# Rescheduling the Vector engine's gate work of the attention phase into the layer-norm waits of the next batch

A Trainium2 kernel in raw Bass, reviewed for correctness before it was run.

## The reference

~~~python
import numpy as np
import jax
import jax.numpy as jnp
def _softmax(x, axis=-1):
    return jax.nn.softmax(x, axis=axis)
def _gelu(x):
    return jax.nn.gelu(x, approximate=True)
def _silu(x):
    return jax.nn.silu(x)
def _sigmoid(x):
    return jax.nn.sigmoid(x)
def _layernorm(x, axis=-1, eps=1e-05):
    m = jnp.mean(x, axis=axis, keepdims=True)
    v = jnp.var(x, axis=axis, keepdims=True)
    return (x - m) / jnp.sqrt(v + eps)
def _scatter_add(tgt, idx, src, axis=0):
    return tgt.at[idx].add(src)
def _segment_sum(src, seg, n):
    return jax.ops.segment_sum(src, seg, n)
kernel_name = 'mk_audio_tower_d1_tok_audfeat1024_r4_abd26c'
def setup_inputs(seed: int=0):
    np.random.seed(seed)
    _w = jnp.asarray
    def _rec_inputs():
        import jax
        import jax.numpy as jnp
        _rk = jax.random.key(seed)
        x = -0.000125008 + 0.999885 * jax.random.normal(jax.random.fold_in(_rk, 1), (16, 2048, 64), jnp.float32)
        return x
    x = _rec_inputs()
    def _L0_tok_setup():
        import jax, jax.numpy as jnp
        import numpy as np
        PATCH_LEN = 16
        STRIDE = 8
        D_MODEL = 256
        INPUT_DIM = 64
        B, L = (64, 2048)
        PATCH_DIM = INPUT_DIM * PATCH_LEN
        EPS = 1e-05
        def _patchify(x):
            n_patches = (L - PATCH_LEN) // STRIDE + 1
            starts = jnp.arange(n_patches) * STRIDE
            idx = starts[:, None] + jnp.arange(PATCH_LEN)
            patches = x[:, idx, :]
            patches = jnp.transpose(patches, (0, 1, 3, 2))
            return patches.reshape(x.shape[0], n_patches, PATCH_DIM)
        key = jax.random.key(seed)
        k1, k2, k3 = jax.random.split(key, 3)
        x = jax.random.normal(k1, (B, L, INPUT_DIM), dtype=jnp.float32)
        W = jax.random.normal(k2, (PATCH_DIM, D_MODEL), dtype=jnp.float32) / np.sqrt(PATCH_DIM)
        b = jnp.zeros((D_MODEL,), dtype=jnp.float32)
        gamma = jnp.ones((PATCH_DIM,), dtype=jnp.float32)
        beta = jnp.zeros((PATCH_DIM,), dtype=jnp.float32)
        return {'x': x, 'W': W, 'b': b, 'gamma': gamma, 'beta': beta}
    _L0_tok_all = _L0_tok_setup()
    _L0_tok_in = {k: v for k, v in _L0_tok_all.items() if k in ('W', 'b', 'gamma', 'beta')}
    del _L0_tok_all
    def _L0_attn_setup():
        import jax, jax.numpy as jnp
        import numpy as np
        import math
        B, S, D, H, DH = (4, 512, 256, 8, 64)
        SCALE = 1.0 / math.sqrt(DH)
        EPS = 1e-08
        def _xavier(key, shape, gain):
            std = gain * np.sqrt(2.0 / (shape[0] + shape[1]))
            return (jax.random.normal(key, shape, jnp.float32) * std).astype(jnp.float32)
        def _stable_lse(a, b):
            m = jnp.maximum(a, b)
            return m + jnp.log1p(jnp.exp(-jnp.abs(a - b)))
        key = jax.random.key(seed)
        ks = jax.random.split(key, 7)
        return {'x': jax.random.normal(ks[0], (B, S, D), jnp.float32), 'W_q': _xavier(ks[1], (H * DH, D), 0.1), 'W_k': _xavier(ks[2], (H * DH, D), 0.1), 'W_v': _xavier(ks[3], (D, D), 1.0), 'W_alpha_w': jax.random.normal(ks[4], (H * DH, D), jnp.float32) * 0.01, 'W_alpha_b': jnp.ones((H * DH,), jnp.float32), 'W_o': _xavier(ks[5], (D, D), 0.1)}
    _L0_attn_all = _L0_attn_setup()
    _L0_attn_in = {k: v for k, v in _L0_attn_all.items() if k in ('W_q', 'W_k', 'W_v', 'W_alpha_w', 'W_alpha_b', 'W_o')}
    del _L0_attn_all
    def _L0_ffn_setup():
        import jax, jax.numpy as jnp
        import numpy as np
        B, T, E, C, H, G = (2, 512, 8, 256, 512, 16)
        key = jax.random.key(seed)
        ks = jax.random.split(key, 7)
        return {'hidden_states': jax.random.normal(ks[0], (B, T, C), jnp.float32), 'w_red': jax.random.normal(ks[1], (C, G), jnp.float32) * 0.02, 'wg': jax.random.normal(ks[2], (E, G), jnp.float32), 'W1': jax.random.normal(ks[3], (E, C, H), jnp.float32) * 0.02, 'b1': jax.random.normal(ks[4], (E, H), jnp.float32) * 0.02, 'W2': jax.random.normal(ks[5], (E, H, C), jnp.float32) * 0.02, 'b2': jax.random.normal(ks[6], (E, C), jnp.float32) * 0.02}
    _L0_ffn_all = _L0_ffn_setup()
    _L0_ffn_in = {k: v for k, v in _L0_ffn_all.items() if k in ('w_red', 'wg', 'W1', 'b1', 'W2', 'b2')}
    del _L0_ffn_all
    return {'x': x, 'L0_tok_W': _L0_tok_in['W'], 'L0_tok_b': _L0_tok_in['b'], 'L0_tok_gamma': _L0_tok_in['gamma'], 'L0_tok_beta': _L0_tok_in['beta'], 'L0_attn_W_q': _L0_attn_in['W_q'], 'L0_attn_W_k': _L0_attn_in['W_k'], 'L0_attn_W_v': _L0_attn_in['W_v'], 'L0_attn_W_alpha_w': _L0_attn_in['W_alpha_w'], 'L0_attn_W_alpha_b': _L0_attn_in['W_alpha_b'], 'L0_attn_W_o': _L0_attn_in['W_o'], 'L0_ffn_w_red': _L0_ffn_in['w_red'], 'L0_ffn_wg': _L0_ffn_in['wg'], 'L0_ffn_W1': _L0_ffn_in['W1'], 'L0_ffn_b1': _L0_ffn_in['b1'], 'L0_ffn_W2': _L0_ffn_in['W2'], 'L0_ffn_b2': _L0_ffn_in['b2']}
def reference(x, L0_tok_W, L0_tok_b, L0_tok_gamma, L0_tok_beta, L0_attn_W_q, L0_attn_W_k, L0_attn_W_v, L0_attn_W_alpha_w, L0_attn_W_alpha_b, L0_attn_W_o, L0_ffn_w_red, L0_ffn_wg, L0_ffn_W1, L0_ffn_b1, L0_ffn_W2, L0_ffn_b2):
    import jax
    import jax.numpy as jnp
    def _L0_tok_ref(x, W, b, gamma, beta):
        import jax, jax.numpy as jnp
        import numpy as np
        PATCH_LEN = 16
        STRIDE = 8
        D_MODEL = 256
        INPUT_DIM = 64
        B, L = (64, 2048)
        PATCH_DIM = INPUT_DIM * PATCH_LEN
        EPS = 1e-05
        def _patchify(x):
            n_patches = (L - PATCH_LEN) // STRIDE + 1
            starts = jnp.arange(n_patches) * STRIDE
            idx = starts[:, None] + jnp.arange(PATCH_LEN)
            patches = x[:, idx, :]
            patches = jnp.transpose(patches, (0, 1, 3, 2))
            return patches.reshape(x.shape[0], n_patches, PATCH_DIM)
        p = _patchify(x)
        mu = jnp.mean(p, axis=-1, keepdims=True)
        var = jnp.mean(jnp.square(p - mu), axis=-1, keepdims=True)
        p_norm = (p - mu) * jax.lax.rsqrt(var + EPS) * gamma + beta
        return jnp.einsum('bnk,kd->bnd', p_norm, W) + b
    def _L0_attn_ref(x, W_q, W_k, W_v, W_alpha_w, W_alpha_b, W_o):
        import jax, jax.numpy as jnp
        import numpy as np
        import math
        B, S, D, H, DH = (4, 512, 256, 8, 64)
        SCALE = 1.0 / math.sqrt(DH)
        EPS = 1e-08
        def _xavier(key, shape, gain):
            std = gain * np.sqrt(2.0 / (shape[0] + shape[1]))
            return (jax.random.normal(key, shape, jnp.float32) * std).astype(jnp.float32)
        def _stable_lse(a, b):
            m = jnp.maximum(a, b)
            return m + jnp.log1p(jnp.exp(-jnp.abs(a - b)))
        Bx, Sx, _ = x.shape
        q = (x @ W_q.T).reshape(Bx, Sx, H, DH)
        k = (x @ W_k.T).reshape(Bx, Sx, H, DH)
        v = x @ W_v.T
        b = (q * k).sum(-1) * SCALE
        alpha = (x @ W_alpha_w.T + W_alpha_b).reshape(Bx, Sx, H, DH)
        a = -jax.nn.softplus(alpha).sum(-1)
        vs = jnp.sign(v)
        vs = jnp.where(vs == 0, jnp.ones_like(vs), vs)
        vl = jnp.log(jnp.abs(v) + EPS)
        ln0 = b[:, 0]
        nm0 = b[:, 0, :, None] + vl[:, 0, None, :]
        sg0 = jnp.broadcast_to(vs[:, 0, None, :], nm0.shape)
        y0 = (sg0 * jnp.exp(nm0 - ln0[..., None])).sum(-2)
        def step(carry, inp):
            ln, nm, sg = carry
            a_t, b_t, vl_t, vs_t = inp
            ln = _stable_lse(a_t + ln, b_t)
            dec = a_t[..., None] + nm
            new = b_t[..., None] + vl_t[:, None, :]
            m = jnp.maximum(dec, new)
            ssum = sg * jnp.exp(dec - m) + vs_t[:, None, :] * jnp.exp(new - m)
            nsg = jnp.sign(ssum)
            nsg = jnp.where(nsg == 0, jnp.ones_like(nsg), nsg)
            nm = m + jnp.log(jnp.abs(ssum) + EPS)
            y = (nsg * jnp.exp(nm - ln[..., None])).sum(-2)
            return ((ln, nm, nsg), y)
        xs = (jnp.moveaxis(a[:, 1:], 1, 0), jnp.moveaxis(b[:, 1:], 1, 0), jnp.moveaxis(vl[:, 1:], 1, 0), jnp.moveaxis(vs[:, 1:], 1, 0))
        _, ys = jax.lax.scan(step, (ln0, nm0, sg0), xs)
        y = jnp.concatenate([y0[:, None, :], jnp.moveaxis(ys, 0, 1)], axis=1)
        return y @ W_o.T
    def _L0_ffn_ref(hidden_states, w_red, wg, W1, b1, W2, b2):
        import jax, jax.numpy as jnp
        import numpy as np
        B, T, E, C, H, G = (2, 512, 8, 256, 512, 16)
        b, t, c = hidden_states.shape
        x = hidden_states.reshape(-1, c)
        x_red = x @ w_red
        wg_n = wg / jnp.maximum(jnp.linalg.norm(wg, axis=1, keepdims=True), 0.0001)
        logits = x_red @ wg_n.T
        gates = jax.nn.softmax(logits, axis=1)
        scores = jnp.max(gates, axis=1)
        idx = jnp.argmax(gates, axis=1)
        h = jnp.einsum('nc,ech->neh', x, W1) + b1[None]
        h = jnp.take_along_axis(h, idx[:, None, None], axis=1)[:, 0, :]
        h = jax.nn.gelu(h, approximate=False)
        o = jnp.einsum('nh,ehc->nec', h, W2) + b2[None]
        o = jnp.take_along_axis(o, idx[:, None, None], axis=1)[:, 0, :]
        o = o * scores[:, None]
        return o.reshape(b, t, c)
    h = _L0_tok_ref(x, L0_tok_W, L0_tok_b, L0_tok_gamma, L0_tok_beta)
    h = h + _L0_attn_ref(_layernorm(h, axis=-1), L0_attn_W_q, L0_attn_W_k, L0_attn_W_v, L0_attn_W_alpha_w, L0_attn_W_alpha_b, L0_attn_W_o)
    h = h + _L0_ffn_ref(_layernorm(h, axis=-1), L0_ffn_w_red, L0_ffn_wg, L0_ffn_W1, L0_ffn_b1, L0_ffn_W2, L0_ffn_b2)
    return h
_drawn_inputs = setup_inputs
def setup_inputs(seed=0):
    import zlib
    import numpy as np
    out = dict(_drawn_inputs(seed))
    spreads = {'L0_tok_b': (0.0, 0.1),
     'L0_tok_gamma': (1.0, 0.2),
     'L0_tok_beta': (0.0, 0.1),
     'L0_attn_W_alpha_b': (1.0, 0.6)}
    factors = {'L0_attn_W_q': 64.0,
     'L0_attn_W_k': 64.0,
     'L0_ffn_w_red': 5.156,
     'L0_ffn_wg': 5.201,
     'L0_ffn_W1': 5.155,
     'L0_ffn_b1': 8.0,
     'L0_ffn_W2': 5.01,
     'L0_ffn_b2': 8.0,
     'L0_attn_W_alpha_w': 4.801}
    for name, (base, spread) in spreads.items():
        noise = np.random.default_rng([zlib.crc32(name.encode()), seed]).standard_normal(out[name].shape)
        drawn = base * np.exp(spread * noise) if base else spread * noise
        out[name] = jnp.asarray(drawn.astype(out[name].dtype))
    for name, factor in factors.items():
        out[name] = (out[name] * factor).astype(out[name].dtype)
    return out
~~~

## The kernel before

This version passed the check below.

Parts that the change does not touch are left out, as marked.

~~~python
from contextlib import ExitStack
import numpy as np
import concourse.bass as bass
from concourse import mybir
F32 = mybir.dt.float32
F16 = mybir.dt.float16
I32 = mybir.dt.int32
U32 = mybir.dt.uint32
ALU = mybir.AluOpType
ACT = mybir.ActivationFunctionType
AX = mybir.AxisListType.X
P = 128
B, L, DIN = 16, 2048, 64
STRIDE, PATCH = 8, 16
GROUP = STRIDE * DIN
NG = L // STRIDE
NTOK = (L - PATCH) // STRIDE + 1
KG = GROUP // P
KC = 2 * KG
D = 256
DC = D // P
HEADS, DH = 8, 64
HD = HEADS * DH
E, FF = 8, 512
FC = FF // P
TILES = 2 * B
CH = 32
NCH = 2 * P // CH
CT = P // CH
ROWC = D + 2
SLOTS = (B * NTOK + E * (P - 1)) // P
RING = 6
ROUNDS, REST = divmod(SLOTS, RING)
LN_EPS = 1e-5
V_EPS = 1e-8
NEG = -1.0e30
OUT_OF_RANGE = 1 << 20
ROUND = 1.5 * 2 ** 23
WS = 64.0
SPAN = CH + 1
class Steps:
# ... lines 42 to 45 left out
    def step(self, instruction):
        instruction.then_inc(self.sem, 1)
        self.done += 1
    def settle(self, hold=lambda engine, value: value):
        self.engine.wait_ge(self.sem, hold(self.engine, self.base + self.done))
    def end(self):
        assert self.done == self.per, (self.done, self.per)
def build(nc, x, tok_W, tok_b, tok_gamma, tok_beta, W_q, W_k, W_v, W_aw, W_ab, W_o,
          w_red, wg, W1, b1, W2, b2, out):
    with ExitStack() as ctx:
        def sb(name, shape, dt=F32):
            return ctx.enter_context(nc.sbuf_tensor(name, shape, dt))
        def sem(name):
            return ctx.enter_context(nc.semaphore(name))
        token_rows = nc.dram_tensor("token_rows", [B, NTOK, ROWC], F32, kind="Internal").ap()
        lam_by_chunk = nc.dram_tensor("lam_by_chunk", [B, NCH, HEADS, SPAN], F32, kind="Internal").ap()
        lam_by_head = nc.dram_tensor("lam_by_head", [B * HEADS, 2 * P], F32, kind="Internal").ap()
        out_rows = out.rearrange("b n d -> (b n) d")
        banks = ctx.enter_context(nc.psum_tensor("banks", [P, 8, 512], F32))
# ... lines 65 to 581 left out
                if not (isinstance(b, int) and b == 0):
                    act.wait_ge(s["tok_done"], 2 * b)
                af(gT[:, :, j * P:j * P + P], bank(0).rearrange("p (k g) -> p k g", k=KG), ACT.Copy).then_inc(s["xt_evac"], 1)
            def split_xn(b):
                act.wait_ge(s["xnt_ready"], b + 1)
                if not (isinstance(b, int) and b == 0):
                    act.wait_ge(s["vt_ready"], b)
                af(xnT_h[:].rearrange("p c t -> p (c t)"), bank(1), ACT.Copy).then_inc(s["xhi_done"], 1)
            def copy_q(b, j, first=False):
                act.wait_ge(s["q_ready"], 2 * b + j + 1)
                if not (first and j == 0):
                    act.wait_ge(s["qk_done"], 2 * b + j)
                af(q_sb, bank(4), ACT.Copy).then_inc(s["q_copied"], 1)
            def log_part(b, j, first=False):
                t = 2 * b + j
                steps.begin(t)
                act.wait_ge(s["al_copied"], t + 1)
                if not (first and j == 0):
                    act.wait_ge(s["sp_done"], t)
                steps.step(af(sp, al, ACT.Abs))
                steps.settle()
                steps.step(af(sp, sp, ACT.Exp, scale=-1.0))
                steps.settle()
                steps.end()
                af(sp, sp, ACT.Ln, bias=one_col[:]).then_inc(s["ln_done"], 1)
            def split_v(b):
                act.wait_ge(s["u_done"], b + 1)
                if not (isinstance(b, int) and b == 0):
                    act.wait_ge(s["vo_ready"], b)
                af(vT_h[:].rearrange("p c t -> p (c t)"), u[:].rearrange("p c t -> p (c t)"), ACT.Identity,
                   bias=minus_veps[:]).then_inc(s["vh_done"], 1)
            def keep_vo(b):
                act.wait_ge(s["vo_ready"], b + 1)
                if isinstance(b, int) and b == 0:
                    act.wait_ge(s["wsplit_lo"], 8)
                af(vo[:, bass.ds(2 * b, 2), :].rearrange("p t d -> p (t d)"), bank(4), ACT.Copy,
                   scale=1.0 / WS).then_inc(s["vo_copied"], 1)
            def split_expert(n):
                act.wait_ge(s["w_in"], 32 * n + 32)
                af(w1h[:, n, :], stage1[:], ACT.Copy).then_inc(s["w_hi"], 1)
                af(w2h[:, bass.ds(2 * n, 2), :].rearrange("p q d -> p (q d)"), stage2[:], ACT.Copy).then_inc(s["w_hi"], 1)
            def step(b, first=False, ahead=2):
                if not first:
                    split_v(b - 1)
                    keep_vo(b - 1)
                copy_q(b, 0, first)
                log_part(b, 0, first)
                if ahead >= 2:
                    keep_xT(b + 2, 0)
                copy_q(b, 1)
                if ahead >= 2:
                    keep_xT(b + 2, 1)
                log_part(b, 1)
                split_expert(b)
                if ahead >= 1:
                    split_xn(b + 1)
            for j in range(2):
                keep_xT(0, j)
            for j in range(2):
                keep_xT(1, j)
            split_xn(0)
            step(0, first=True)
            with act.Fori(1, B - 2) as b:
                step(b)
            step(B - 2, ahead=1)
            step(B - 1, ahead=0)
            split_v(B - 1)
            keep_vo(B - 1)
            act.wait_ge(s["gate_args"], 1)
            af(late["ea"], late["ea"], ACT.Exp).then_inc(s["gate_exp"], 1)
            act.wait_ge(s["gate_args"], 2)
            af(late["eb"], late["eb"], ACT.Exp).then_inc(s["gate_exp"], 1)
            act.wait_ge(s["lam_slots_done"], 1)
            for c in range(1, NCH, 2):
                act.dma_start(lam_by_chunk[:, c], lam_slots[:, c, :]).then_inc(s["lam_out"], 16)
            def keep_ends(p):
                act.wait_ge(s["l_ready"], p + 1)
                af(lst[:], bank(4, D), ACT.Copy).then_inc(s["l_copied"], 1)
            def keep_xT2(t, w):
                act.wait_ge(s["t2_ready"], t + 1)
                if not (isinstance(t, int) and t < 2):
                    act.wait_ge(s["lg_done"], t - 1)
                af(xT2[:, w, :], bank(6, D), ACT.Copy).then_inc(s["t2_evac"], 1)
            def store_rows(b, j):
                act.wait_ge(s["row_done"], 2 * b + j + 1)
                n = min(P, NTOK - j * P)
                act.dma_start(token_rows[b, j * P:j * P + n], rows[0:n, bass.ds(2 * b + j, 1), :].rearrange("p a b -> p (a b)")
                              ).then_inc(s["table_in"], 16)
            keep_ends(0)
            for k in range(2, 4):
                keep_xT2(k - 2, k % 2)
                store_rows(0, k % 2)
            with act.Fori(1, TILES // 4) as p:
                keep_ends(p)
                for k in range(4):
                    keep_xT2(4 * p + k - 2, k % 2)
                    store_rows(2 * p - 1 if k < 2 else 2 * p, k % 2)
            for k in range(2):
                keep_xT2(TILES - 2 + k, k)
                store_rows(B - 1, k)
            act.wait_ge(s["r_args"], 1)
            af(t8.rearrange("p t e -> p (t e)"), t8.rearrange("p t e -> p (t e)"), ACT.Exp).then_inc(s["r_exp"], 1)
            def split_rows(i):
                act.wait_ge(s["xdt_ready"], i + 1)
                if not (isinstance(i, int) and i == 0):
                    act.wait_ge(s["m1_ready"], i)
                af(xh.rearrange("p c t -> p (c t)"), bank(2, D), ACT.Copy).then_inc(s["xdh_done"], 1)
            def gelu(i):
                act.wait_ge(s["m1_ready"], i + 1)
                if not (isinstance(i, int) and i == 0):
                    act.wait_ge(s["gt_ready"], i)
                af(gel, bank(0), ACT.Gelu).then_inc(s["gelu_done"], 1)
            def split_gelu(i, w):
                act.wait_ge(s["gt_ready"], i + 1)
                if not (isinstance(i, int) and i < 2):
                    act.wait_ge(s["m2_ready"], i - 1)
                af(gh[:, w].rearrange("p f t -> p (f t)"), bank(4 + w), ACT.Copy).then_inc(s["gh_done"], 1)
            def slots(g, count=RING, first=False, last=False):
                for w in range(count):
                    i = RING * g + w
                    if not (last and w == count - 1):
                        split_rows(i + 1)
                    gelu(i)
                    if not (first and w == 0):
                        split_gelu(i - 1, (w - 1) % 2)
            split_rows(0)
            slots(0, first=True)
            with act.Fori(1, ROUNDS) as g:
                slots(g)
            slots(ROUNDS, REST, last=True)
            split_gelu(SLOTS - 1, (REST - 1) % 2)
        @block.vector
        def _(dve):
            tt, ts, stt = nc.vector.tensor_tensor, nc.vector.tensor_scalar, nc.vector.scalar_tensor_tensor
            copy, reduce, scan = nc.vector.tensor_copy, nc.vector.tensor_reduce, nc.vector.tensor_tensor_scan
            def wide(ap, shape):
                return ap.unsqueeze(2).to_broadcast(shape)
            def repeated(ap, shape):
                return ap.unsqueeze(1).to_broadcast(shape)
            def weights_lo(n, dst):
                dve.wait_ge(s["wsplit_hi"], n + 1)
                hi, lo = dst
                stt(lo, bank(n), WS, hi, ALU.mult, ALU.subtract).then_inc(s["wsplit_lo"], 1)
            dve.wait_ge(s["consts"], 1)
            dve.wait_ge(s["tok_w_in"], 96)
            prep = Steps(dve, s["router_steps"], 7)
            prep.begin(0)
            nc.vector.memset(gT[:, :, 2 * P:2 * P + 1], 0.0)
            for t2 in range(2):
                half = slice(DIN * t2, DIN * t2 + DIN)
                prep.step(copy(gam[half, :], gam_raw[half, t2::2]))
                prep.step(copy(bet[half, :], bet_raw[half, t2::2]))
            prep.settle()
            copy(beta_wide, wide(bet[:], [P, KC, P])).then_inc(s["beta_wide_ready"], 1)
            dve.wait_ge(s["misc_in"], 16 * 8)
            prep.step(tt(wg_sq[:], wg_sb[:], wg_sb[:], ALU.mult))
            prep.settle()
            reduce(wg_norm[:, 0:1], wg_sq[:], AX, ALU.add).then_inc(s["router_norm"], 1)
            for n in range(8):
                m, c = n // 2, n % 2
                if n < 6:
                    weights_lo(n, (wqka_h[:, c, m * HD:m * HD + HD], wqka_l[:, c, m * HD:m * HD + HD]))
                else:
                    hi, lo = ((wv_h, wv_l), (wo_h, wo_l))[n - 6]
                    weights_lo(n, (hi[:].rearrange("p c o -> p (c o)"), lo[:].rearrange("p c o -> p (c o)")))
            dve.wait_ge(s["bias_ready"], 1)
            tt(wtok, wtok, wide(gam[:], [P, KC, D]), ALU.mult).then_inc(s["gamma_done"], 1)
            tt(tok_bias[:], bank(1, D), tok_b_wide[:], ALU.add)
            dve.wait_ge(s["router_root"], 1)
            prep.step(ts(wg_norm[:, 1:2], wg_norm[:, 1:2], 1e-4, None, ALU.max))
            prep.settle()
            prep.step(nc.vector.reciprocal(wg_norm[:, 0:1], wg_norm[:, 1:2]))
            prep.settle()
            prep.end()
            ts(wg_sb[:], wg_sb[:], wg_norm[:, 0:1], None, ALU.mult).then_inc(s["router_prep"], 1)
            def prologue_rest():
                dve.wait_ge(s["router_t"], 1)
                copy(router_T, banks[0:16, 5, 0:D + E]).then_inc(s["router_weights"], 1)
                copy(colsum[:], bank(4, D))
                dve.wait_ge(s["bias_split"], 1)
                stt(bias_hl[:], bias_hi, minus_low[:], bias_in, ALU.mult, ALU.add).then_inc(s["bias_done"], 1)
                dve.wait_ge(s["router_mm"], 1)
                copy(wrg[:].rearrange("p c e -> p (c e)"), banks[:, 6, 0:DC * E]).then_inc(s["tokprep"], 1)
                dve.wait_ge(s["bias_done"], 1)
                dve.wait_ge(s["tokprep"], 1)
            gsteps = Steps(dve, s["gst_steps"], 3)
            lsteps = Steps(dve, s["ln_steps"], 7)
            ssteps = Steps(dve, s["sp_steps"], 1)
            usteps = Steps(dve, s["u_steps"], 1)
            def group_stats(b):
                gsteps.begin(b)
                dve.wait_ge(s["x_in"], 16 * (b + 1))
                if not (isinstance(b, int) and b == 0):
                    dve.wait_ge(s["tok_done"], 2 * b)
                for j in range(2):
                    gsteps.step(nc.vector.bn_stats(gst6[:, j, :], xg[:, j, :]))
                gsteps.settle(apart)
                gsteps.step(nc.vector.bn_aggr(gst[:, 0, :], gst6[:, 0, :]))
                nc.vector.bn_aggr(gst[:, 1, :], gst6[:, 1, :]).then_inc(s["gst_done"], 1)
                gsteps.end()
            def normalise(b, j, between=None):
                t = 2 * b + j
                lsteps.begin(t)
                dve.wait_ge(s["tok_done"], t + 1)
                nxt = banks[:, 2 + j, D:D + 2]
                lsteps.step(tt(sm[:, 0:2], gst[:, j, :], nxt, ALU.add))
                lsteps.settle()
                lsteps.step(stt(sm[:, 3:4], sm[:, 0:1], -0.5, gst[:, j, 0:1], ALU.mult, ALU.add))
                lsteps.step(ts(sm[:, 2:3], sm[:, 1:2], 0.5, LN_EPS, ALU.mult, ALU.add))
                lsteps.settle()
                stt(sm[:, 4:5], sm[:, 3:4], sm[:, 3:4], sm[:, 2:3], ALU.mult, ALU.add).then_inc(s["var_ready"], 1)
                dve.wait_ge(s["rstd_ready"], 2 * t + 1)
                lsteps.step(stt(sm[:, 6:7], sm[:, 0:1], -0.5, sm[:, 5:6], ALU.mult, ALU.mult))
                lsteps.settle()
                lsteps.step(stt(tokc, colsum[:], sm[:, 6:7], tok_bias[:], ALU.mult, ALU.add))
                lsteps.settle()
                h = rows[:, bass.ds(t, 1), 0:D].rearrange("p a b -> p (a b)")
                stt(h, bank(2 + j, D), sm[:, 5:6], tokc, ALU.mult, ALU.add).then_inc(s["h_done"], 1)
                if between:
                    between()
                dve.wait_ge(s["h_done"], apart(dve, t + 1))
                lsteps.step(nc.vector.bn_stats(lst6[:], h))
                lsteps.settle(apart)
                lsteps.step(nc.vector.bn_aggr(sm[:, 9:11], lst6[:]))
                lsteps.settle()
                lsteps.end()
                ts(sm[:, 7:8], sm[:, 10:11], LN_EPS, None, ALU.add).then_inc(s["var_ready"], 1)
                dve.wait_ge(s["rstd_ready"], 2 * t + 2)
                if not (isinstance(b, int) and b == 0):
                    dve.wait_ge(s["xnt_ready"], b)
                ts(xn[:, j, :], h, sm[:, 9:10], sm[:, 8:9], ALU.subtract, ALU.mult).then_inc(s["xn_ready"], 1)
            def split_xn(b):
                dve.wait_ge(s["xhi_done"], b + 1)
                if not (isinstance(b, int) and b == 0):
                    dve.wait_ge(s["vt_ready"], b)
                tt(xnT_l[:].rearrange("p c t -> p (c t)"), bank(1), xnT_h[:].rearrange("p c t -> p (c t)"),
                   ALU.subtract).then_inc(s["xlo_done"], 1)
            def gate_b_products(b, j):
                t = 2 * b + j
                dve.wait_ge(s["k_ready"], t + 1)
                dve.wait_ge(s["q_copied"], t + 1)
                stt(qk, bank(5), DH ** -0.5 / (WS * WS), q_sb, ALU.mult, ALU.mult).then_inc(s["qk_done"], 1)
            def gate_b(b, j):
                dve.wait_ge(s["qk_done"], 2 * b + j + 1)
                reduce(bsum[:, j, bass.ds(b * HEADS, HEADS)], qk.rearrange("p (h d) -> p h d", h=HEADS), AX, ALU.add)
            def alpha(b, j, first=False):
                t = 2 * b + j
                dve.wait_ge(s["al_ready"], t + 1)
                if not (first and j == 0):
                    dve.wait_ge(s["sp_done"], t)
                stt(al, bank(6), 1.0 / WS, alpha_bias[:], ALU.mult, ALU.add).then_inc(s["al_copied"], 1)
            def gate_a(b, j):
                t = 2 * b + j
                ssteps.begin(t)
                dve.wait_ge(s["ln_done"], t + 1)
                dve.wait_ge(s["al_copied"], t + 1)
                ssteps.step(stt(al, al, 0.0, sp, ALU.max, ALU.add))
                ssteps.settle()
                ssteps.end()
                reduce(asum[:, j, bass.ds(b * HEADS, HEADS)], al.rearrange("p (h d) -> p h d", h=HEADS), AX,
                       ALU.add).then_inc(s["sp_done"], 1)
            flat_u = u[:].rearrange("p c t -> p (c t)")
            def guard_v(b):
                usteps.begin(b)
                dve.wait_ge(s["vt_ready"], b + 1)
                if not (isinstance(b, int) and b == 0):
                    dve.wait_ge(s["vh_done"], b)
                usteps.step(ts(flat_u, bank(7), 0.0, 2 * V_EPS, ALU.is_ge, ALU.mult))
                usteps.settle()
                usteps.end()
                stt(flat_u, bank(7), 1.0 / WS, flat_u, ALU.mult, ALU.add).then_inc(s["u_done"], 1)
            def split_v(b):
                dve.wait_ge(s["vh_done"], b + 1)
                dve.wait_ge(s["u_done"], b + 1)
                if not (isinstance(b, int) and b == 0):
                    dve.wait_ge(s["vo_ready"], b)
                stt(vT_l[:].rearrange("p c t -> p (c t)"), flat_u, V_EPS, vT_h[:].rearrange("p c t -> p (c t)"),
                    ALU.subtract, ALU.subtract).then_inc(s["vl_done"], 1)
            def step(b, first=False, ahead=2):
                if not first:
                    split_v(b - 1)
                if ahead >= 1:
                    normalise(b + 1, 0)
                    normalise(b + 1, 1, between=lambda: alpha(b, 0, first))
                else:
                    alpha(b, 0, first)
                gate_b_products(b, 0)
                if ahead >= 2:
                    group_stats(b + 2)
                gate_b(b, 0)
                gate_a(b, 0)
                alpha(b, 1)
                gate_b_products(b, 1)
                gate_b(b, 1)
                guard_v(b)
                gate_a(b, 1)
                if ahead >= 1:
                    split_xn(b + 1)
            group_stats(0)
            prologue_rest()
            normalise(0, 0)
            normalise(0, 1)
            group_stats(1)
            split_xn(0)
            step(0, first=True)
            with dve.Fori(1, B - 2) as b:
                step(b)
            step(B - 2, ahead=1)
            step(B - 1, ahead=0)
            split_v(B - 1)
            T = 2 * P
            gate = Steps(dve, s["gate_steps"], 10)
            gate.begin(0)
            dve.wait_ge(s["ba_ready"], 1)
            dve.wait_ge(s["tok_done"], TILES)
            dve.wait_ge(s["al_ready"], TILES)
            gate.step(copy(late["bT"], bank(0, T)))
            gate.step(ts(late["aT"], bank(1, T), -1.0, None, ALU.mult))
            gate.step(nc.vector.memset(late["m"][:, 0:1], NEG))
            gate.step(nc.vector.memset(late["r"][:, 0:1], 0.0))
            gate.step(nc.vector.memset(lam_slots[:, :, 0:1], 0.0))
            gate.settle()
            gate.step(scan(late["m"][:, 1:T + 1], late["aT"], late["bT"], NEG, ALU.add, ALU.max))
            gate.settle()
            gate.step(tt(late["ea"], late["aT"], late["m"][:, 0:T], ALU.add))
            gate.settle()
            tt(late["ea"], late["ea"], late["m"][:, 1:T + 1], ALU.subtract).then_inc(s["gate_args"], 1)
            tt(late["eb"], late["bT"], late["m"][:, 1:T + 1], ALU.subtract).then_inc(s["gate_args"], 1)
            dve.wait_ge(s["gate_exp"], 2)
            gate.step(scan(late["r"][:, 1:T + 1], late["ea"], late["eb"], 0.0, ALU.mult, ALU.add))
            gate.settle()
            gate.step(nc.vector.reciprocal(late["bT"], late["r"][:, 1:T + 1]))
            gate.step(tt(late["ea"], late["ea"], late["r"][:, 0:T], ALU.mult))
            gate.settle()
            gate.end()
            tt(late["lam"], late["ea"], late["bT"], ALU.mult).then_inc(s["lam_done"], 1)
            tt(lam_slots[:, :, 1:SPAN], late["ea"].rearrange("p (c s) -> p c s", c=NCH),
               late["bT"].rearrange("p (c s) -> p c s", c=NCH), ALU.mult).then_inc(s["lam_slots_done"], 1)
            esteps = Steps(dve, s["es_steps"], 2)
            hsteps = Steps(dve, s["h2_steps"], 3)
            class Chunk:
                def __init__(self, p, k):
                    self.p, self.k, self.t = p, k, 4 * p + k
                    self.first = isinstance(p, int) and p == 0
                def scan(self):
                    esteps.begin(self.t)
                    dve.wait_ge(s[f"lam_in_{self.k}"], 16 * self.p + 16)
                    scan(resp[:, 0:HEADS, :].rearrange("p h s -> p (h s)"), decay_in[:].rearrange("p h s -> p (h s)"),
                         lam_tile[:, self.k, :], 0.0, ALU.add, ALU.mult).then_inc(s["lam_used"], 1)
                def sum_heads(self):
                    dve.wait_ge(s["lam_used"], self.t + 1)
                    esteps.step(reduce(wsum[:], resp[:, :, 1:SPAN].rearrange("p h s -> p s h"), AX, ALU.add))
                def keep_ends(self):
                    k = self.k
                    if not self.first:
                        dve.wait_ge(s["l_ready"], self.p)
                    col = 64 * (k // 2) + CH * (k % 2)
                    end = resp[:, 0:HEADS, CH:SPAN].rearrange("p h s -> p (h s)")
                    esteps.step(stt(ends[:, k, col:col + CH].rearrange("p (c h) -> p c h", c=CT),
                                    repeated(end, [P, CT, HEADS]), last_row[:], mask4[:], ALU.add, ALU.mult))
                def spread(self):
                    esteps.settle()
                    esteps.end()
                    tt(wbd[:, self.k, :].rearrange("p (c s) -> p c s", c=CT), repeated(wsum[:], [P, CT, CH]),
                       chunk_mask[:], ALU.mult).then_inc(s["es_ready"], 1)
            def head_decays(p):
                dve.wait_ge(s["lam_head_in"], 32 * p + 32)
                scan(qst[:], head_state_in[:], lam_head, 0.0, ALU.add, ALU.mult).then_inc(s["q_done"], 1)
            def normalise2(t, k):
                row = rows[:, bass.ds(t, 1), :].rearrange("p a b -> p (a b)")
                stats = sm[:, 2 * (k % 2):2 * (k % 2) + 2]
                dve.wait_ge(s["rstd2_ready"], t + 1)
                if not (isinstance(t, int) and t < 2):
                    dve.wait_ge(s["t2_ready"], t - 1)
                ts(xn2[:, k % 2, :], row[:, 0:D], stats[:, 0:1], stats[:, 1:2], ALU.subtract,
                   ALU.mult).then_inc(s["xn2_ready"], 1)
                copy(row[:, D:D + 2], stats).then_inc(s["row_done"], 1)
            def slot(p, k, ahead):
                t = 4 * p + k
                chunk = Chunk(p + 1, k)
                hsteps.begin(t)
                row = rows[:, bass.ds(t, 1), :].rearrange("p a b -> p (a b)")
                stats = sm[:, 2 * (k % 2):2 * (k % 2) + 2]
                mean, rstd = stats[:, 0:1], stats[:, 1:2]
                if ahead:
                    chunk.scan()
                dve.wait_ge(s["out_ready"], t + 1)
                tt(row[:, 0:D], bank(2 + k % 2, D), row[:, 0:D], ALU.add).then_inc(s["h2_done"], 1)
                if ahead and k == 3:
                    head_decays(p + 1)
                if not (isinstance(p, int) and t == 0):
                    normalise2(t - 1, (k + 1) % 2)
                if ahead:
                    chunk.sum_heads()
                dve.wait_ge(s["h2_done"], apart(dve, t + 1))
                hsteps.step(nc.vector.bn_stats(lst6[:], row[:, 0:D]))
                if ahead:
                    chunk.keep_ends()
                hsteps.settle(apart)
                hsteps.step(nc.vector.bn_aggr(stats, lst6[:]))
                if ahead:
                    chunk.spread()
                hsteps.settle()
                hsteps.step(ts(rstd, rstd, LN_EPS, None, ALU.add))
                hsteps.end()
            def pair(p, ahead=True):
                for k in range(4):
                    slot(p, k, ahead)
            dve.wait_ge(s["consts2"], 1)
            head_decays(0)
            for k in range(4):
                chunk = Chunk(0, k)
                chunk.scan()
                chunk.sum_heads()
                chunk.keep_ends()
                chunk.spread()
            pair(0)
            with dve.Fori(1, 7) as p:
                pair(p)
            pair(7, ahead=False)
            normalise2(TILES - 1, 1)
            T8 = [P, TILES, E]
            r = Steps(dve, s["r_steps"], 46)
            r.begin(0)
            dve.wait_ge(s["lg_done"], TILES)
            r.step(copy(lg.rearrange("p t e -> p (t e)"), bank(7, TILES * E)))
            r.step(nc.vector.memset(zer, 0.0))
            r.settle()
            r.step(reduce(mx, lg, AX, ALU.max))
            r.settle()
            tt(t8, lg, wide(mx, T8), ALU.subtract).then_inc(s["r_args"], 1)
            r.step(tt(oh, lg, wide(mx, T8), ALU.is_ge))
            r.settle()
            r.step(tt(oh, oh, repeated(rank_w[:], T8), ALU.mult))
            r.settle()
            r.step(reduce(mw, oh, AX, ALU.max))
            r.settle()
            r.step(tt(oh, repeated(rank_w[:], T8), wide(mw, T8), ALU.is_equal))
            r.settle()
            tt(oh, oh, wide(valid[:], T8), ALU.mult).then_inc(s["oh_ready"], 1)
            dve.wait_ge(s["r_exp"], 1)
            r.step(reduce(sumexp, t8, AX, ALU.add))
            r.settle()
            r.step(nc.vector.reciprocal(score, sumexp))
            r.settle()
            r.step(copy(score_parts[:, 0], score))
            r.settle()
            r.step(tt(score_parts[:, 1], score, score_parts[:, 0], ALU.subtract))
            dve.wait_ge(s["counts"], 1)
            r.step(copy(tot.rearrange("p t e -> p (t e)"), bank(1, TILES * E)))
            r.settle()
            for e in range(E):
                r.step(scan(cum[:, :, e], tot[:, :, e], zer[:, 0:TILES], 0.0, ALU.add, ALU.add))
            r.settle()
            r.step(tt(t8, cum, tot, ALU.subtract))
            over_thr = lg.rearrange("p t e -> p (t e)").rearrange("p (e t) -> p e t", e=E)
            r.step(tt(over_thr, wide(cum[:, TILES - 1, :], [P, E, 32]), repeated(thr[:], [P, E, 32]), ALU.is_gt))
            r.settle()
            r.step(reduce(ntile, over_thr, AX, ALU.add))
            r.settle()
            r.step(scan(tend, ntile, zer[:, 0:E], 0.0, ALU.add, ALU.add))
            r.settle()
            r.step(tt(tstart, tend, ntile, ALU.subtract))
            r.settle()
            r.step(ts(tstart, tstart, float(P), None, ALU.mult))
            flat8 = t8.rearrange("p t e -> p (t e)")
            r.step(tt(flat8, bank(0, TILES * E), flat8, ALU.add))
            r.settle()
            r.step(tt(t8, t8, repeated(tstart, T8), ALU.add))
            r.settle()
            r.step(tt(t8, t8, oh, ALU.mult))
            r.settle()
            r.step(reduce(posf, t8, AX, ALU.add))
            r.settle()
            r.step(tt(posf, posf, pad_pos[:], ALU.add))
            r.settle()
            r.step(ts(posd, posf, 1.0 / P, -(P - 1) / (2 * P), ALU.mult, ALU.add))
            r.settle()
            r.step(ts(magic, posd, ROUND, None, ALU.add))
            r.settle()
            r.step(ts(posd, magic, ROUND, None, ALU.subtract))
            r.settle()
            r.step(stt(posm, posd, -float(P), posf, ALU.mult, ALU.add))
            TS = [P, TILES, SLOTS]
            tt(in_slot, wide(posd, TS), repeated(slot_no[:], TS), ALU.is_equal).then_inc(s["in_slot_ready"], 1)
            r.settle()
            dve.wait_ge(s["in_slot_ready"], 1)
            for h in range(2):
                r.step(tt(carried[:, :, 2 + h, :], in_slot, wide(score_parts[:, h], TS), ALU.mult))
            r.settle()
            for q in range(4):
                eight = slice(8 * q, 8 * q + 8)
                tt(at_place[:, eight], wide(posm[:, eight], [P, 8, P]), repeated(place[:], [P, 8, P]),
                   ALU.is_equal).then_inc(s["places_ready"], 1)
            S7 = [P, SLOTS, E - 1]
            r.step(tt(cmp8[:, :, 0:E - 1], wide(slot_no[:], S7), repeated(tend[:, 0:E - 1], S7), ALU.is_ge))
            r.settle()
            r.step(reduce(slotf, cmp8[:, :, 0:E - 1], AX, ALU.add))
            r.settle()
            copy(sloti, slotf).then_inc(s["experts_ready"], 1)
            dve.wait_ge(s["found_ready"], 1)
            r.step(copy(found.rearrange("p v i -> p (v i)"), banks[:, 5, 0:4 * SLOTS]))
            r.settle()
            r.step(stt(id1, found[:, 0], 64.0, found[:, 1], ALU.mult, ALU.add))
            r.step(tt(slot_score, found[:, 2], found[:, 3], ALU.add))
            r.settle()
            r.step(ts(slot_id, id1, -1.0, 0.0, ALU.add, ALU.max))
            r.step(nc.vector.memset(slot_ids[:, SLOTS - RING:SLOTS, 1], 0))
            r.step(ts(empty, id1, 0.0, float(OUT_OF_RANGE), ALU.is_equal, ALU.mult))
            r.settle()
# ... lines 1092 to 1145 left out
        def _(pool):
# ... lines 1147 to 1150 left out
            def clear(ap, value=0.0):
                made.step(g.memset(ap, value))
            def select(ap, pattern, base, cm, op, fill):
                made.settle()
                made.step(g.affine_select(out=ap, in_=ap, pattern=pattern, compare_op=op, fill=fill, base=base,
                                          channel_multiplier=cm))
            NE, GE = ALU.not_equal, ALU.is_ge
# ... lines 1158 to 1223 left out
            def expert_lo(n):
                pool.wait_ge(s["w_hi"], apart(pool, 2 * n + 1))
                ptt(w1l[:, n, :], stage1[:], w1h[:, n, :], ALU.subtract).then_inc(s["w_lo"], 1)
                pool.wait_ge(s["w_hi"], apart(pool, 2 * n + 2))
                two = lambda w: w[:, bass.ds(2 * n, 2), :].rearrange("p q d -> p (q d)")
                ptt(two(w2l), stage2[:], two(w2h), ALU.subtract).then_inc(s["w_lo"], 1)
            roots(0, 0)
# ... lines 1231 to 1242 left out
            TS = [P, TILES, SLOTS]
# ... lines 1244 to 1246 left out
            def load(w, ids):
                pool.indirect_dma_start(xr[:, w, :], None, token_rows.rearrange("b n c -> (b n) c"),
                                        bass.IndirectOffsetOnAxis(ap=ids.bitcast(U32), axis=0),
                                        bounds_check=B * NTOK - 1, oob_is_err=False).then_inc(s[f"row_in_{w}"], 16)
            def store(i, w):
                pool.wait_ge(s["y_done"], apart(pool, i + 1))
                pool.indirect_dma_start(out_rows, bass.IndirectOffsetOnAxis(ap=ring_ids[:, w, 0:1].bitcast(U32), axis=0),
                                        yo[:, w, :], None, bounds_check=B * NTOK - 1,
                                        oob_is_err=False).then_inc(s[f"y_out_{w}"], 16)
            pool.wait_ge(s["table_in"], 16 * TILES)
# ... lines 1257 to 1269 left out
def kernel(x, L0_tok_W, L0_tok_b, L0_tok_gamma, L0_tok_beta, L0_attn_W_q, L0_attn_W_k, L0_attn_W_v,
# ... lines 1271 to 1280 left out
    for name, value in given.items():
        a = np.ascontiguousarray(value)
        arrays["in_" + name] = a
        args.append(nc.dram_tensor("in_" + name, a.shape, mybir.dt.from_np(a.dtype), kind="ExternalInput").ap())
    args.append(nc.dram_tensor("out", (B, NTOK, D), F32, kind="ExternalOutput").ap())
# ... lines 1286 to 1288 left out
~~~

## The change

The Vector engine stalls in `normalise` while another engine returns the reciprocal roots, and again until `h` has landed. The change splits `gate_a` into `gate_a_terms` and `gate_a_sum`. It carries the second tile's gate reductions of batch b-1 into step b and runs them, with `alpha(b, 0)` and `gate_b_products(b, 0)`, inside those waits. The arithmetic is meant to stay the same, with an epilogue for the last batch.

~~~diff
--- before.py
+++ after.py
@@ -778,9 +778,10 @@
                 gsteps.settle(apart)
                 gsteps.step(nc.vector.bn_aggr(gst[:, 0, :], gst6[:, 0, :]))
                 nc.vector.bn_aggr(gst[:, 1, :], gst6[:, 1, :]).then_inc(s["gst_done"], 1)
                 gsteps.end()
-            def normalise(b, j, between=None):
+            def normalise(b, j, fill=()):
+                at_root, at_h, at_root2 = fill or (lambda: None,) * 3
                 t = 2 * b + j
                 lsteps.begin(t)
                 dve.wait_ge(s["tok_done"], t + 1)
                 nxt = banks[:, 2 + j, D:D + 2]
@@ -789,24 +790,25 @@
                 lsteps.step(stt(sm[:, 3:4], sm[:, 0:1], -0.5, gst[:, j, 0:1], ALU.mult, ALU.add))
                 lsteps.step(ts(sm[:, 2:3], sm[:, 1:2], 0.5, LN_EPS, ALU.mult, ALU.add))
                 lsteps.settle()
                 stt(sm[:, 4:5], sm[:, 3:4], sm[:, 3:4], sm[:, 2:3], ALU.mult, ALU.add).then_inc(s["var_ready"], 1)
+                at_root()
                 dve.wait_ge(s["rstd_ready"], 2 * t + 1)
                 lsteps.step(stt(sm[:, 6:7], sm[:, 0:1], -0.5, sm[:, 5:6], ALU.mult, ALU.mult))
                 lsteps.settle()
                 lsteps.step(stt(tokc, colsum[:], sm[:, 6:7], tok_bias[:], ALU.mult, ALU.add))
                 lsteps.settle()
                 h = rows[:, bass.ds(t, 1), 0:D].rearrange("p a b -> p (a b)")
                 stt(h, bank(2 + j, D), sm[:, 5:6], tokc, ALU.mult, ALU.add).then_inc(s["h_done"], 1)
-                if between:
-                    between()
+                at_h()
                 dve.wait_ge(s["h_done"], apart(dve, t + 1))
                 lsteps.step(nc.vector.bn_stats(lst6[:], h))
                 lsteps.settle(apart)
                 lsteps.step(nc.vector.bn_aggr(sm[:, 9:11], lst6[:]))
                 lsteps.settle()
                 lsteps.end()
                 ts(sm[:, 7:8], sm[:, 10:11], LN_EPS, None, ALU.add).then_inc(s["var_ready"], 1)
+                at_root2()
                 dve.wait_ge(s["rstd_ready"], 2 * t + 2)
                 if not (isinstance(b, int) and b == 0):
                     dve.wait_ge(s["xnt_ready"], b)
                 ts(xn[:, j, :], h, sm[:, 9:10], sm[:, 8:9], ALU.subtract, ALU.mult).then_inc(s["xn_ready"], 1)
@@ -829,14 +831,15 @@
                 dve.wait_ge(s["al_ready"], t + 1)
                 if not (first and j == 0):
                     dve.wait_ge(s["sp_done"], t)
                 stt(al, bank(6), 1.0 / WS, alpha_bias[:], ALU.mult, ALU.add).then_inc(s["al_copied"], 1)
-            def gate_a(b, j):
+            def gate_a_terms(b, j):
                 t = 2 * b + j
                 ssteps.begin(t)
                 dve.wait_ge(s["ln_done"], t + 1)
                 dve.wait_ge(s["al_copied"], t + 1)
                 ssteps.step(stt(al, al, 0.0, sp, ALU.max, ALU.add))
+            def gate_a_sum(b, j):
                 ssteps.settle()
                 ssteps.end()
                 reduce(asum[:, j, bass.ds(b * HEADS, HEADS)], al.rearrange("p (h d) -> p h d", h=HEADS), AX,
                        ALU.add).then_inc(s["sp_done"], 1)
@@ -859,23 +862,27 @@
                     ALU.subtract, ALU.subtract).then_inc(s["vl_done"], 1)
             def step(b, first=False, ahead=2):
                 if not first:
                     split_v(b - 1)
+                nothing = lambda: None
+                old = (lambda: gate_a_terms(b - 1, 1), lambda: gate_a_sum(b - 1, 1), lambda: gate_b(b - 1, 1))
+                if first:
+                    old = (nothing,) * 3
+                new = (lambda: alpha(b, 0, first), lambda: gate_b_products(b, 0))
                 if ahead >= 1:
-                    normalise(b + 1, 0)
-                    normalise(b + 1, 1, between=lambda: alpha(b, 0, first))
+                    normalise(b + 1, 0, (old[0], nothing, old[1]))
+                    normalise(b + 1, 1, (old[2], new[0], new[1]))
                 else:
-                    alpha(b, 0, first)
-                gate_b_products(b, 0)
+                    for work in old + new:
+                        work()
                 if ahead >= 2:
                     group_stats(b + 2)
                 gate_b(b, 0)
-                gate_a(b, 0)
+                gate_a_terms(b, 0)
+                gate_a_sum(b, 0)
                 alpha(b, 1)
                 gate_b_products(b, 1)
-                gate_b(b, 1)
                 guard_v(b)
-                gate_a(b, 1)
                 if ahead >= 1:
                     split_xn(b + 1)
             group_stats(0)
             prologue_rest()
@@ -887,8 +894,11 @@
             with dve.Fori(1, B - 2) as b:
                 step(b)
             step(B - 2, ahead=1)
             step(B - 1, ahead=0)
+            gate_a_terms(B - 1, 1)
+            gate_a_sum(B - 1, 1)
+            gate_b(B - 1, 1)
             split_v(B - 1)
             T = 2 * P
             gate = Steps(dve, s["gate_steps"], 10)
             gate.begin(0)
~~~

## The check

The check is the build for the chip, then a run in the instruction-level simulator with its race detector on. The run must end, and the outputs must be finite and agree with the reference within bounds. The ways it can end:

A. it passes
B. a data race: two accesses to the same memory (SBUF, PSUM or DRAM) that nothing orders, a PSUM bank conflict among them
C. a semaphore race: a wait that different increments can meet, or an increment or clear that is not ordered with a wait and can change what the wait sees
D. deadlock or hang: instructions wait on each other for ever, whether the build finds the cycle, the simulator stops, or the run times out
E. NaN or inf turns up in an output or on the way
F. wrong values: finite, but they differ from the reference by more than the check allows
G. a read of memory that was never written or still holds another tile's data, or an access out of bounds
H. the build refuses the kernel: no space, an operand or instruction that the hardware rules do not allow, or a check of the builder such as low-precision accumulation
I. the chip stops the program with an error

## The review, before the run

**Coverage.** Step 0 has `old = (nothing,) * 3`. Steps 1 to 15 each handle (b-1, 1) and (b, 0), and the three calls after `step(B - 1, ahead=0)` handle (15, 1). Every column group of `asum` and `bsum` is written once. `sp_done`, `qk_done` and `al_copied` still total 32. `(lambda: None,) * 3` is a tuple of three callables. With `ahead=0`, `old + new` runs all five pieces in a legal order.

**`al` and `sp`.**
- `alpha(b-1, 1)` writes `al` in step b-1, and `log_part(b-1, 1)` on ACT reads it.
- `gate_a_terms(b-1, 1)` has t = 2b-1, so it waits for `ln_done` and `al_copied` at 2b.
- `gate_a_sum` raises `sp_done` to 2b during `normalise(b+1, 0)`.
- `alpha(b, 0)` waits for `sp_done >= 2b` and comes later, at `at_h` of `normalise(b+1, 1)`. ACT's `log_part(b, 0)` waits for the same value before it overwrites `sp`. Safe.

**`sp_steps`.** `begin` and `settle` now lie in different functions, but no other `ssteps.begin` falls between them. The base is 2b-1 and the wait is 2b. `lsteps` has its own semaphore and still counts seven steps.

**`qk` and `q_sb`.** `gate_b(b-1, 1)` waits for `qk_done >= 2b` and reads `qk` at `at_root` of `normalise(b+1, 1)`. `gate_b_products(b, 0)` overwrites `qk` at `at_root2`, later on the same engine and after several settled waits. Of Vector's semaphores, `copy_q` waits only for `qk_done`, whose order is unchanged.

**Deadlock.**
- The postponed gates wait only for ACT's `log_part(b-1, 1)`, which needs nothing from Vector step b. That is looser than before.
- One tightened edge is `gate_b_products(b, 0)`. It now precedes `xn_ready` of (b+1, 1), so `k_ready` and `q_copied` at 2b+1 must not depend on that tile.
- `alpha(b, 0)` already imposed this on the neighbouring alpha product. `copy_q(b, 0)` on ACT needs `q_ready` at 2b+1 and `qk_done` at 2b, and comes after `keep_vo(b-1)`, fed by `split_v(b-1)` at the top of the step. No cycle is visible.

**`sm`, `gst`, PSUM.** The inserted work touches no `sm` or `gst` column. It reads banks 5 and 6 behind `k_ready` and `al_ready`, and in these steps ACT reads neither bank.

**Scratch aliasing.** `tokc`, `al` and `qk` are views defined out of sight. `al` is now live across the `tokc` write of `normalise(b+1, 0)`, and so is `qk`. If `tokc` shared bytes with either, the values would be wrong. Nothing shown suggests it.

**Least trusted place: `bsum` at the end.**
- `gate_b` raises no semaphore, so its write is published only by a later Vector increment. `colsum` relies on the same pattern, so the checker accepts it.
- Formerly the order was `gate_b(15, 1)`, `guard_v`, `gate_a(15, 1)`, so `sp_done == 32` covered `bsum`.
- Now `gate_a_sum(B - 1, 1)` raises `sp_done` to 32 before `gate_b(B - 1, 1)` runs. The next increment covering `bsum` is `vl_done` in `split_v(B - 1)`.
- If TensorE gates its `bsum` transposes on `sp_done` alone and issues them before the last output product, nothing orders the final `bsum` write and its read.
- ACT and Vector both place `split_v(B - 1)` (and ACT also `keep_vo(B - 1)`) before their gate sections. If TensorE follows the same layout, it waits for `vl_done` before the transposes, and that covers `bsum`. This is the likelier arrangement, but the code is not shown.

**Build and numerics.** The operand forms are unchanged except for b-1 in the slice, which `keep_vo(b - 1)` already uses. A few more loop expressions are a minor register risk. The same operations act on the same values, so no rounding changes.

Chances: A 0.70, B 0.16, C 0.01, D 0.04, E 0.005, F 0.05, G 0.005, H 0.03, I 0.00.

Forecast: A.

## The result

The version failed with a data race.

~~~text
RaceCondition: Single-core race (core 0)
WRITE(early) without proper synchronization with prior op READ(early) which is DVE instruction #652, but this WRITE is only synchronized with DVE instructions through #651.
Prior Instruction I-3838 : DVE TensorReduce wait:S[qk_done]>=30 out=[dt.float32@bsum_set+240:[[256, 128], [1, 8]]] in=[dt.float32@early_set+4612:[[6272, 128], [64, 8], [1, 64]]] op=AluOpType.add axis=AxisListType.X 
Current Instruction I-3844 : DVE TensorScalarPtr wait:S[q_copied]>=31 out=[dt.float32@early_set+4612:[[6272, 128], [1, 512]]] in=[dt.float32@banks_set+2560:[[4096, 128], [1, 512]], 0.000030517578125, dt.float32@early_set+4100:[[6272, 128], [1, 512]]] op0=AluOpType.mult reverse0=False op1=AluOpType.mult reverse1=False apply_transpose=False is_tensor_scalar_addr=False is_scalar_tensor_tensor=True is_tensor_tensor_scan=False negate_second_output=False  update:S[qk_done]++1
~~~

## The repair

A later version passed the same check. Against the failing version:

~~~diff
--- before.py
+++ after.py
@@ -858,19 +858,19 @@
                 dve.wait_ge(s["u_done"], b + 1)
                 if not (isinstance(b, int) and b == 0):
                     dve.wait_ge(s["vo_ready"], b)
                 stt(vT_l[:].rearrange("p c t -> p (c t)"), flat_u, V_EPS, vT_h[:].rearrange("p c t -> p (c t)"),
                     ALU.subtract, ALU.subtract).then_inc(s["vl_done"], 1)
             def step(b, first=False, ahead=2):
                 if not first:
                     split_v(b - 1)
                 nothing = lambda: None
-                old = (lambda: gate_a_terms(b - 1, 1), lambda: gate_a_sum(b - 1, 1), lambda: gate_b(b - 1, 1))
+                old = (lambda: gate_b(b - 1, 1), lambda: gate_a_terms(b - 1, 1), lambda: gate_a_sum(b - 1, 1))
                 if first:
                     old = (nothing,) * 3
                 new = (lambda: alpha(b, 0, first), lambda: gate_b_products(b, 0))
                 if ahead >= 1:
                     normalise(b + 1, 0, (old[0], nothing, old[1]))
                     normalise(b + 1, 1, (old[2], new[0], new[1]))
                 else:
                     for work in old + new:
                         work()
~~~

## Why

The fault is a write-after-read on `qk` that no wait orders. It occurs only in the last step, `step(B - 1, ahead=0)`.

The message fixes the place. `gate_b` waits with `dve.wait_ge(s["qk_done"], 2 * b + j + 1)`, and the value 30 belongs to batch 14, tile 1. `gate_b_products` waits with `dve.wait_ge(s["q_copied"], t + 1)`, and the value 31 gives t = 30, which is batch 15, tile 0. Both calls occur in step 15: the first is `gate_b(b - 1, 1)` and the second is `gate_b_products(b, 0)`.

With `ahead=0` there is no `normalise` to hold the pieces, so the code runs `for work in old + new:`. The Vector order is:

1. `gate_a_terms(14, 1)`
2. `gate_a_sum(14, 1)`, which raises `sp_done` to 30
3. `gate_b(14, 1)`, which reads `qk` and increments nothing
4. `alpha(15, 0)`, which waits for `al_ready` and for `sp_done` at 30
5. `gate_b_products(15, 0)`, which waits for `k_ready` and `q_copied` and then writes `qk`

The `sp_done` wait proves completion only up to step 2, the operation just before the read. This agrees with "only synchronized with DVE instructions through #651", the read being #652. `alpha` increments `al_copied`, but Vector does not wait for it before the write. `q_copied` does not help either. ACT's `copy_q` waits for `qk_done`, which counts the writes of `qk`, not the reduction that reads it. `k_ready` comes from code that is left out, and the message shows that it carried nothing past #651.

Steps 1 to 14 are different. There `old[2]`, the `gate_b`, runs at `at_root` of `normalise(b + 1, 1)`. `gate_b_products` runs at `at_root2`, after several `lsteps.settle` waits on later Vector operations. Those trips ran without a report before step 15.

The version before was ordered too. `gate_b(b, 1)` came ahead of `guard_v(b)` and `gate_a(b, 1)`, so the settle in each of them and the `sp_done` increment followed the read. The change turned that order round.

The repair alters one tuple, so that `gate_b(b - 1, 1)` comes first and the two halves of `gate_a` follow. In step 15 the read of `qk` is then followed by `gate_a_terms`, its settle in `gate_a_sum`, and the `sp_done` increment. `alpha(15, 0)` waits for `sp_done` at 30 before the write of `qk`. Both waits cover an operation issued after the read on the same in-order engine. This cures the missing order and does not merely silence the checker. The surviving order of `gate_b(b, 0)`, `gate_a`, `alpha(b, 1)`, `gate_b_products(b, 1)` relies on the same chain.

In the `ahead >= 1` branch the new tuple order only moves the same work to other slots. That move was not needed for this report. The three epilogue calls, with `gate_b(B - 1, 1)` last, are unchanged in the version that passed. They are therefore not a fault that this check sees.

Which left-out wait covers the final `bsum` write is not shown. That #651 is exactly the `gate_a_sum` reduction is read from the code order, since the message does not name it.

## On a chip

Harm on a chip is unlikely but not shown either way. The PSUM page calls VectorE's queue strict FIFO, and another Vector operation (`alpha`) lies between the read and the write, but the VectorE page's measurements of stale data without a wait concern a read after a write, and no write after a read between two Vector instructions is measured.

## The review in hindsight

The review examined the right buffer and stopped one branch short. It wrote that `gate_b_products(b, 0)` overwrites `qk` "at `at_root2`, later on the same engine and after several settled waits". That holds only for `ahead >= 1`.

For the other branch it said "With `ahead=0`, `old + new` runs all five pieces in a legal order", with no wait named. Writing out those five pieces shows `gate_b` after `gate_a_sum`. The only wait directly on a Vector operation between the read and the write is then `sp_done` at 30, raised before the read.

The review had the needed principle in hand. It noted that `gate_b` raises no semaphore and that `gate_a_sum` now raises `sp_done` before `gate_b` runs. It applied this only to `bsum` in the epilogue, which the repaired version leaves as it was and which passed. It put 0.16 on B, and the only possible race it named was at that place, not on `qk`.

## What to carry to other kernels

When work is moved into the gaps of another routine, check each path that lacks the routine, such as the last trip, because the waits that ordered the work disappear with it. For a Vector operation that reads a buffer and increments nothing, find the later operation on that engine whose increment is waited for before the next overwrite. If those two operations are swapped, the same wait value can cover one operation fewer. Program order on one engine did not satisfy this race detector, even for a write after a read.
